# A change to a kernel

A Trainium2 kernel in raw Bass. Each change is traced through the code before it is run; then its result is given, and at the end why.

## The inputs

The reference program's inputs, by name, type and shape:

~~~text
x: float32 [4, 512, 256]
ctx_768: float32 [4, 1601, 192]
L0_attn_Wq: float32 [256, 256]
L0_attn_Wk: float32 [256, 256]
L0_attn_Wv: float32 [256, 256]
L0_attn_Wo: float32 [256, 256]
L0_attn_gamma: float32 [16]
L0_attn_beta: float32 [16]
L0_xattn_Wq: float32 [256, 512]
L0_xattn_Wk: float32 [192, 512]
L0_xattn_Wv: float32 [192, 512]
L0_xattn_Wo: float32 [512, 256]
L0_xattn_bo: float32 [256]
L0_ffn_gate_w: float32 [8, 256]
L0_ffn_w1: float32 [8, 512, 256]
L0_ffn_w2: float32 [8, 256, 512]
L0_ffn_w3: float32 [8, 512, 256]
~~~

## The kernel

This version passes the check below. Parts that the changes do not touch are left out, as marked.

~~~python
import concourse.bass as bass
from concourse import mybir
from contextlib import ExitStack
B, T, D = 4, 512, 256
P = 128
NT = T // P
KC = D // P
SH, SF = 16, 16
L, C = 1601, 192
XH, XD = 8, 64
INNER = XH * XD
E, FF = 8, 512
# ... lines 13 to 16 left out
PAIRS = XH // 2
NL = (L + P - 1) // P
LROWS = [min(P, L - P * j) for j in range(NL)]
TOP = 2
RW = D + 4
SLOTS_E = B * T
# ... lines 23 to 27 left out
BSTART = [0, 400, 800, L - BW]
BEDGE = [0, 402, 802, 1202, L]
NB = len(BSTART)
def decoder_layer(nc, x, xt, ctxt, wqkv, wo_s, gamma, beta, wq, wk, wv, wo_x, bo, gate, w1, w3, w2, out):
# ... lines 32 to 36 left out
    ctx = ExitStack()
    with ctx:
        def sem(name):
            return ctx.enter_context(nc.semaphore(name))
        def keep(name, shape, dt=f32):
            return ctx.enter_context(nc.sbuf_tensor(name, shape, dt))
        def stage_buffers(stack):
            return lambda name, shape, dt=f32: stack.enter_context(nc.sbuf_tensor(name, shape, dt))
# ... lines 45 to 53 left out
        PS = ctx.enter_context(nc.psum_tensor("PS", [P, 8, 512], f32))
        both = ExitStack()
# ... lines 56 to 93 left out
        mxp = sxx("mxp", [P, 2, 2, NT, NB])
# ... lines 95 to 100 left out
        first = ExitStack()
        c_first = stage_buffers(first)("c_first", [P, 2, L])
        first.close()
        NP = 4
        PX = sxx("PX", [P, NP, 2, T])
        def raw_context(b, k):
            return c_first[:, :, BEDGE[k]:BEDGE[k + 1]] if isinstance(b, int) and b == 0 \
# ... lines 108 to 111 left out
        V = sxx("V", [P, NL, INNER])
# ... lines 113 to 182 left out
        def bank(k, n=512, rows=P):
# ... lines 184 to 189 left out
        def split3(pe, o, lh, ll, rh, rl, first, last):
            pe.matmul(o, lh, rh, start=first, stop=False)
# ... lines 192 to 208 left out
            "cen_ok", "sq_ok", "var_ok", "sd_ok", "fn_ok", "nrm_ok", "gm_ok", "feat_ok"))
        g2_ok, feat2_ok = sem("g2_ok"), sem("feat2_ok")
        hi_ok, lo_ok = sem("hi_ok"), sem("lo_ok")
        tq_mm, tk_mm, qT_ok, kT_ok = sem("tq_mm"), sem("tk_mm"), sem("qT_ok"), sem("kT_ok")
        sc_mm, sqr_ok, mask_ok, av_mm = sem("sc_mm"), sem("sqr_ok"), sem("mask_ok"), sem("av_mm")
        osb_ok, ot_mm, y_ok, yt_mm, yh_ok, yl_ok = (sem(n) for n in (
            "osb_ok", "ot_mm", "y_ok", "yt_mm", "yh_ok", "yl_ok"))
        o_mm, res_ok = sem("o_mm"), sem("res_ok")
        lnv_ok, lnr_ok, x1_ok = sem("lnv_ok"), sem("lnr_ok"), sem("x1_ok")
        ld_bo = sem("ld_bo")
        xconst = sem("xconst")
        ld_c = [sem(f"ld_c{k}") for k in range(2)]
        c_hi, c_lo = sem("c_hi"), sem("c_lo")
        xs_ok, xb_ok = sem("xs_ok"), sem("xb_ok")
        misc_mm, misc_hi, misc_ok = sem("misc_mm"), sem("misc_hi"), sem("misc_ok")
        mx_mm, mx_ok, hmax_ok = sem("mx_mm"), sem("mx_ok"), sem("hmax_ok")
        st_mm, exp_ok, pv_mm = sem("st_mm"), sem("exp_ok"), sem("pv_mm")
        pa_ok, o_ok = sem("pa_ok"), sem("o_ok")
        rec_ok, head_ok, oh_ok, ol_ok = sem("rec_ok"), sem("head_ok"), sem("oh_ok"), sem("ol_ok")
        xln_ch, xlnv_ok, xlnr_ok, x2_ok = sem("xln_ch"), sem("xlnv_ok"), sem("xlnr_ok"), sem("x2_ok")
        ld_z = sem("ld_z")
        ld_g, ld_y = sem("ld_g"), [sem(f"ld_y{k}") for k in range(B)]
        y_begun = sem("y_begun")
        ld_e, w_ok = [sem(f"ld_e{k}") for k in range(2)], sem("w_ok")
        ld_d, w2_ok = [sem(f"ld_d{k}") for k in range(2)], sem("w2_ok")
        iota_ok, low_ok, tok_ok = sem("iota_ok"), sem("low_ok"), sem("tok_ok")
        rt_sh, rt_ex, route = (sem(n) for n in ("rt_sh", "rt_ex", "route"))
        taken_ok, slot_ok, sc_ok, tab_ok = (sem(n) for n in ("taken_ok", "slot_ok", "sc_ok", "tab_ok"))
        xb_in = [sem(f"xb_in{k}") for k in range(3)]
        y_sc = [sem(f"y_sc{k}") for k in range(3)]
        xt_mm, xc_ok, h1_mm, h3_mm, silu_ok, hm_ok = (sem(n) for n in (
            "xt_mm", "xc_ok", "h1_mm", "h3_mm", "silu_ok", "hm_ok"))
        hT_mm, hc_ok, dn_mm, ys_ok, goal_ch, goal_ok = (sem(n) for n in (
            "hT_mm", "hc_ok", "dn_mm", "ys_ok", "goal_ch", "goal_ok"))
        share_ok = sem("share_ok")
        fln_ch, flnv_ok, flnr_ok, x3_ok, st_out = (sem(n) for n in ("fln_ch", "flnv_ok", "flnr_ok", "x3_ok", "st_out"))
        flnp_ok = sem("flnp_ok")
        def filled_times(j):
            return 16 * (j // 3 + 1)
        U = NL * PAIRS
        NMX = NT * NB
        HQ = 2
        ADDS = NL - 1
        ROUTING = {(1, 6): [("ft", 0)], (1, 8): [("ft", 1)], (1, 10): [("gate",), ("choose", 0)],
                   (1, 11): [("choose", 1)], (1, 12): [("choose", 2)], (2, 0): [("choose", 3)], (2, 1): [("choose", 4)],
                   (2, 2): [("choose", 5)], (2, 4): [("expo",)], (2, 6): [("choose", 6)], (2, 8): [("choose", 7)],
                   (2, 12): [("ranks",), ("settle", 0)], (3, 2): [("settle", 1)], (3, 3): [("settle", 2)], (3, 4): [("settle", 3)],
                   (3, 6): [("settle", 4)], (3, 8): [("settle", 5)],
                   (3, 9): [("scatter", 0)], (3, 10): [("scatter", 1)], (3, 11): [("scatter", 2)], (3, 12): [("scatter", 3)]}
        LAST_ROUTING = {(1, 6): [("ft", 0)], (1, 8): [("ft", 1)], (1, 10): [("gate",), ("choose", 0)],
                        (1, 11): [("choose", 1)], (1, 12): [("choose", 2)], (2, 0): [("choose", 3), ("choose", 4)],
                        (2, 1): [("choose", 5)], (2, 2): [("expo",), ("choose", 6)], (2, 4): [("choose", 7)],
                        (2, 6): [("ranks",), ("settle", 0)], (2, 7): [("settle", 1)], (2, 8): [("settle", 2)],
                        (2, 9): [("settle", 3)], (2, 10): [("counts",), ("plan", 0), ("settle", 4)], (2, 11): [("settle", 5)],
                        (2, 12): [("plan", 1)], (3, 0): [("plan", 2), ("scatter", 0)], (3, 1): [("plan", 3), ("scatter", 1)],
                        (3, 2): [("scatter", 2)], (3, 3): [("plan", 4), ("scatter", 3)], (3, 4): [("plan", 5)],
                        (3, 5): [("plan", 6)], (3, 6): [("plan", 7)], (3, 10): [("load", 0), ("load", 1), ("load", 2)]}
        q3 = PAIRS - 1
        FINISH = {(0, 1): [("total", q3), ("hout", q3, 0)], (1, 0): [("hout", q3, 1)], (1, 1): [("omul", q3)], (2, 0): [("osplit", q3)],
                  (3, 0): [("wo", q3, 0)], (3, 1): [("wo", q3, 1)], (4, 0): [("stats",), ("rsqrt",)], (4, 1): [("norm",)],
                  (5, 1): [("ft", 0)], (6, 0): [("ft", 1)], (6, 1): [("gate",)] + [("choose", n) for n in range(3)],
                  (7, 0): [("expo",)] + [("choose", n) for n in range(3, 6)], (7, 1): [("choose", 6), ("choose", 7)],
                  (8, 0): [("ranks",), ("settle", 0)],
                  (8, 1): [("counts",), ("plan", 0), ("settle", 1), ("settle", 2)], (9, 0): [("settle", n) for n in range(3, 6)],
                  (9, 1): [("scatter", 0), ("plan", 1), ("plan", 2)], (10, 0): [("scatter", 1), ("plan", 3), ("plan", 4)],
                  (10, 1): [("scatter", 2), ("plan", 5), ("plan", 6)], (11, 0): [("scatter", 3), ("plan", 7), ("plan", 8)],
                  (11, 1): [("plan", 9), ("plan", 10)]}
        def early(p, j, first, more):
            steps = []
            if p >= 1 or not first:
                ob, op = (0, p - 1) if p >= 1 else (-1, PAIRS - 1)
                if j == 1:
                    steps += [(ob, ("ocopy", op)), (ob, ("total", op)), (ob, ("hout", op, 0))]
                if j == 3:
                    steps += [(ob, ("omul", op))]
                if j == 5:
                    steps += [(ob, ("osplit", op))]
                if p >= 1 and j in (7, 9):
                    steps += [(ob, ("wo", op, 0 if j == 7 else 1))]
            if p + 1 < PAIRS or more:
# ... lines 289 to 297 stand in the diff
            if p == 0 and first:
                steps += {9: [(0, ("self stats",))], 10: [(0, ("self rsqrt",))], 11: [(0, ("self norm",))]}.get(j, [])
            if p == 0 and not first:
                steps += {9: [(-1, ("stats",))], 10: [(-1, ("rsqrt",))], 11: [(-1, ("norm",))]}.get(j, [])
# ... lines 302 to 312 stand in the diff
                steps += [(1, ("ctx", 1))]
# ... lines 314 to 323 stand in the diff
                steps += [(1, ("v", 0))]
            return steps
        def maxima(p, j, more):
            if (p + 1 < PAIRS or more) and 3 <= j < 3 + NMX // 2:
                return [((p + 1) // PAIRS, ("max", (p + 1) % PAIRS, v)) for v in (2 * j - 6, 2 * j - 5)]
            return []
        def beside(p, j, first, more):
            return early(p, j, first, more) + late(p, j, first, more)
        PROLOGUE = [("xt", 0), ("xt", 1), ("q", 0)] + [("k", 0, k) for k in range(NB)] + [("v", 0)] \
            + [("max", 0, v) for v in range(NMX)] + [("mrow", 0)]
        MISC_KINDS = ("xt", "q", "k", "v", "mrow", "total", "wo", "ft", "gate", "ranks", "counts")
        ORDER = [(0, s) for s in PROLOGUE]
        for bb in range(B):
            ORDER += [(bb + d, s) for p in range(PAIRS) for j in range(NL) for d, s in beside(p, j, bb == 0, bb < B - 1)]
        ORDER += [(B - 1, s) for at in sorted(FINISH) for s in FINISH[at]]
        MISC = {bs: n for n, bs in enumerate(bs for bs in ORDER if bs[1][0] in MISC_KINDS)}
        HIGH = {bs: n for n, bs in enumerate(bs for bs in MISC if bs[1][0] in ("xt", "q", "k"))}
        def misc_bank(b, s):
            return 2 if isinstance(b, int) and b == 0 and s in PROLOGUE else 7
        def misc(b, s):
            return MISC[(b, s)]
        def highs(b, s):
            return HIGH[(b, s)]
        def before(b, p):
            return (b, p - 1) if p >= 1 else (b - 1, PAIRS - 1)
        def last_pair(b, p):
            return b == B - 1 and p == PAIRS - 1
        def added(b, p, t):
            return ADDS * (PAIRS * b + p) + max(t, 1)
        def turn_bank(j):
            return 5 if j == 0 else 4
        VALUES_LATER = {2: [0, 1], 4: [2, 3], 6: [4, 5], 8: [6, 7], 10: [8, 9], 11: [10]}
        BUFFER = (0, 2, 5)
        EARLY_MAX = 5
        def score_buffer(u):
            issued = (u - 1) % NL
            return BUFFER[1] if 3 <= issued <= 10 or issued in (1, 12) else BUFFER[0]
        def max_buffer(b, p, v):
            if isinstance(b, int) and b == 0 and p == 0:
                return BUFFER[0] if v < EARLY_MAX else BUFFER[(1, 2, 0)[(v - EARLY_MAX) % 3]]
            return BUFFER[2 * (v % 2)]
        USES = [(0, s, max_buffer(0, 0, s[2])) for s in PROLOGUE if s[0] == "max"] + [(0, ("scores", 0), score_buffer(0))]
        for bb in range(B):
            for u in range(U):
                if u + 1 < U or bb < B - 1:
                    USES.append((bb + (u + 1) // U, ("scores", (u + 1) % U), score_buffer((u + 1) % U)))
                USES += [(bb + d, s, max_buffer(bb + d, s[1], s[2])) for d, s in maxima(u // NL, u % NL, bb < B - 1)]
        LAST = {}
        for n, (bb, use, at) in enumerate(USES):
            earlier = [(eb, eu) for eb, eu, ea in USES[:n] if ea == at]
            LAST[(bb, use)] = earlier[-1] if earlier else None
        def buffer_read(eng, b, use):
            last = LAST[(b, use)]
            if last is None:
                return
            lb, lu = last
            if lu[0] == "scores":
                eng.wait_ge(exp_ok, U * lb + lu[1] + 1)
            else:
                eng.wait_ge(mx_ok, NMX * (PAIRS * lb + lu[1]) + lu[2] + 1)
        SLOTS = QUADS * NT
        def alongside(n, b):
            first, more = b == 0, b < B - 1
            rest = {0: [("back", 3), ("quad", 3)], 1: [("yt", 1)], 3: [("out", 0)],
                    4: [("out", 1)], 5: [("stats",)], 6: [("rsqrt",)], 8: [("norm",)]}
            own = {0: [("vs", 3)], 12: [("yt", 0)]}
            for g in range(QUADS - 1):
                if g >= 1:
                    own.setdefault(NT * g - 1, []).extend([("turn q", g + 1, 0), ("turn k", g + 1, 0)])
                own.setdefault(NT * g, []).extend([("turn q", g + 1, 1), ("turn k", g + 1, 1)])
                own.setdefault(NT * g + 6, []).extend([("back", g), ("quad", g)])
            ahead = {9: [("split", 0)], 10: [("split", 1)], 11: [("split", 2)], 12: [("split", 3), ("vs", 0)],
                     13: [("vs", 1), ("turn q", 0, 0), ("turn k", 0, 0)], 14: [("vs", 2), ("turn q", 0, 1), ("turn k", 0, 1)],
                     15: [("turn q", 1, 0), ("turn k", 1, 0)]}
            for i in range(NT):
                for after, kind in ((0, "project qk"), (1, "square"), (2, "variance"), (3, "deviation"), (4, "normalise"), (5, "affine")):
                    ahead.setdefault(2 * i + after, []).insert(0, (kind, i))
                ahead.setdefault((1, 2, 5, 6)[i], []).append(("project v", i))
                ahead.setdefault((1, 2, 5, 6)[i], []).append(("vcopy", i))
            if first:
                for k in range(4):
                    own.setdefault((1, 2, 4, 5)[k], []).append(("weights low", k))
            return ([(-1, s) for s in rest.get(n, []) if not first] + [(0, s) for s in own.get(n, [])]
                    + ([(1, s) for s in ahead.get(n, [])] if more else [])
# ... lines 408 to 413 left out
        def turn_at(b, g, q):
            return {(0, 0): (0, 1), (0, 1): (6, 7), (1, 0): (2, 0)}.get((g, q), (0, 1)) if b == 0 else (0, 1)
# ... lines 416 to 418 left out
        def others_first(steps):
            return [ds for ds in steps if ds[1][0] not in LATE] + [ds for ds in steps if ds[1][0] in LATE]
# ... lines 421 to 427 left out
        MEANWHILE = {n: [("ctx", n - 1)] for n in range(1, 1 + NB)}
# ... lines 429 to 434 left out
        HANDOVER += [("cross", ("max", 0, v)) for v in range(12, NMX)] + [("cross", ("mrow", 0))]
        def meanwhile(n, b):
            return MEANWHILE.get(n, []) if b == B - 1 else []
        def started(b, n, least):
            return n >= least or not (isinstance(b, int) and b == 0)
        block = ctx.enter_context(nc.Block())
        @block.sync
        def _(sp):
# ... lines 443 to 460 left out
            def context_in(b, k):
                if not (isinstance(b, int) and b == 0):
# ... lines 463 to 470 left out
            for k in range(NB):
# ... lines 472 to 486 left out
            for b in range(1, B):
                for k in range(NB):
                    context_in(b, k)
                results_begin(b - 1)
            sp.wait_ge(misc_mm, misc(B - 1, ("mrow", PAIRS - 1)) + 1)
# ... lines 492 to 523 left out
        def _(pool):
# ... lines 525 to 543 left out
            def attention(b, more):
# ... lines 545 to 572 left out
            def cross_step(b, s):
# ... lines 574 to 578 left out
                if s[0] == "xcopy":
                    xb = X[:, bass.ds(NT * b, NT), 0:D]
                    if b == 0:
                        pool.wait_ge(misc_mm, misc(0, ("xt", 1)) + 1)
# ... lines 583 to 602 left out
            def add(b, p, t):
                r, sums = LROWS[t], acc[:, p % 2, :, :]
                pool.wait_ge(exp_ok, U * b + NL * p + t + 1)
                if t == 1:
                    if started(b, p, 2):
                        pb, pp = before(*before(b, p))
                        pool.wait_ge(misc_mm, misc(pb, ("total", pp)) + 1)
                    ins = pool.tensor_tensor(sums, PX[:, (NL * p) % NP, :, :], PX[:, (NL * p + 1) % NP, :, :], ALU.add)
                else:
                    pool.wait_ge(pa_ok, added(b, p, t - 1))
                    ins = pool.tensor_tensor(sums[0:r], sums[0:r], PX[0:r, (NL * p + t) % NP, :, :], ALU.add)
                ins.then_inc(pa_ok, 1)
            def cross_attention(b, first, more):
                for p in range(PAIRS):
                    for j in range(NL):
                        if j >= 1 and not last_pair(b, p):
                            add(b, p, j)
                        for d, s in beside(p, j, first, more):
# ... lines 621 to 665 left out
            for j in range(NBLK):
                for s in FINISH.get((j, 0), []):
# ... lines 668 to 670 left out
                for s in FINISH.get((j, 1), []):
# ... lines 672 to 681 left out
        def _(act):
# ... lines 683 to 762 left out
            def attention(b, more):
                for n in range(SLOTS):
                    if n + 1 < SLOTS:
                        squared_scores(b, n + 1)
                    elif more:
# ... lines 768 to 784 left out
            def context_high(b, k):
# ... lines 786 to 793 left out
                if k == 0 and started(b, 0, 1):
                    act.wait_ge(misc_mm, misc(b - 1, ("k", PAIRS - 1, NB - 1)) + 1)
# ... lines 796 to 798 left out
            def cross_step(b, s):
                kind = s[0]
                if kind == "ctx":
# ... lines 802 to 806 left out
                if kind == "ocopy":
                    p = s[1]
                    act.wait_ge(pv_mm, U * b + NL * (p + 1))
# ... lines 810 to 812 left out
                if kind == "osplit":
                    p = s[1]
                    act.wait_ge(head_ok, PAIRS * b + p + 1)
                    if started(b, p, 1):
                        pb, pp = before(b, p)
                        act.wait_ge(misc_mm, misc(pb, ("wo", pp, 1)) + 1)
# ... lines 819 to 824 left out
                if kind not in ("xt", "q", "k", "v", "mrow", "total", "ft"):
                    return
                act.wait_ge(misc_mm, misc(b, s) + 1)
                if kind == "ft":
                    act.copy(xT[:, s[1], :], bank(misc_bank(b, s))).then_inc(misc_ok, 1)
# ... lines 830 to 836 left out
                if kind == "v":
                    r = LROWS[s[1]]
                    act.copy(V[0:r, s[1], :], bank(misc_bank(b, s), rows=r)).then_inc(misc_ok, 1)
                if kind == "mrow":
                    act.activation(MR[:, s[1] % 2, :], bank(misc_bank(b, s)), ACT.Copy, scale=-1.0).then_inc(misc_ok, 1)
                if kind == "total":
                    if started(b, s[1], 1):
                        act.wait_ge(rec_ok, HQ * (PAIRS * b + s[1]))
                    act.copy(total[:, :], bank(misc_bank(b, s))).then_inc(misc_ok, 1)
            def block_in(j):
# ... lines 847 to 855 left out
                first = act.value_load(table[0:1, 1, j:j + 1], min_val=0, max_val=E * SLOTS_E - P)
                act.dma_start(XB[:, j % 3, :], XG[bass.ds(first, P), :]).then_inc(xb_in[j % 3], 16)
            def exponent(b, u):
                p, j = u // NL, u % NL
                act.wait_ge(st_mm, U * b + u + 1)
                if started(b, u, NP):
                    act.wait_ge(pv_mm, U * b + u - NP + 1)
                    ob, ou = (b, u - NP) if u >= NP else (b - 1, u - NP + U)
                    act.wait_ge(pa_ok, added(ob, ou // NL, ou % NL))
# ... lines 865 to 867 left out
            def cross_attention(b, first, more):
                for p in range(PAIRS):
                    for j in range(NL):
                        u = NL * p + j
                        for d, s in early(p, j, first, more):
# ... lines 873 to 876 left out
                        elif more:
                            exponent(b + 1, 0)
                        for d, s in beside(p, j, first, more):
# ... lines 880 to 911 left out
            for j in range(NBLK):
# ... lines 913 to 915 left out
                for s in FINISH.get((j, 0), []):
# ... lines 917 to 921 left out
                for s in FINISH.get((j, 1), []):
# ... lines 923 to 931 left out
        def _(dve):
# ... lines 933 to 1087 left out
            def attention(b, more):
                for n in range(SLOTS):
                    steps = alongside(n, b)
                    if n % NT == NT - 1:
                        quad_out(b, n // NT)
                    for d, s in steps:
                        if s[0] not in LATE + ("x",):
                            step(b + d, s)
                    for d, s in steps:
# ... lines 1097 to 1118 left out
            def cross_statistics(b):
                for i in range(NT):
                    xi = X[:, bass.ds(NT * b + i, 1), 0:D].rearrange("p o d -> p (o d)")
                    hold(dve, misc_ok, misc(b, ("wo", PAIRS - 1, i // 2)) + 1)
# ... lines 1123 to 1136 left out
            def head_out(b, p, q):
                t = slice(T // HQ * q, T // HQ * (q + 1))
                if q == 0:
                    dve.wait_ge(misc_ok, misc(b, ("total", p)) + 1)
# ... lines 1141 to 1152 left out
            def choose(b, n):
                own, other = (wide(S8[:, :, :], [P, NT, E, E], axis) for axis in (3, 2))
                if n == 0:
                    dve.wait_ge(misc_mm, misc(b, ("gate",)) + 1)
                    dve.tensor_copy(S8[:, :, :], bank(7, NT * E).rearrange("p (t e) -> p t e", e=E)).then_inc(misc_ok, 1)
                if n == 1:
                    dve.wait_ge(misc_ok, misc(b, ("gate",)) + 1)
# ... lines 1160 to 1187 left out
            def settle(b, n):
# ... lines 1189 to 1191 left out
                if n == 0:
                    dve.wait_ge(misc_mm, misc(b, ("ranks",)) + 1)
                    dve.tensor_tensor(pos[:, :, :], bank(7, NT * E).rearrange("p (t e) -> p t e", e=E), region[:, :, :], ALU.add)\
                        .then_inc(misc_ok, 1)
                if n == 1:
                    dve.wait_ge(misc_ok, misc(b, ("ranks",)) + 1)
# ... lines 1198 to 1218 left out
            def plan(b, n):
# ... lines 1220 to 1225 left out
                if n == 0:
                    dve.wait_ge(misc_mm, misc(b, ("counts",)) + 1)
                    dve.tensor_copy(count[:, :], bank(7, E)).then_inc(misc_ok, 1)
                if n == 1:
                    dve.wait_ge(misc_ok, misc(b, ("counts",)) + 1)
# ... lines 1231 to 1288 left out
            def cross_step(b, s):
# ... lines 1290 to 1296 left out
                if kind == "ctx":
# ... lines 1298 to 1308 left out
                if kind == "max":
# ... lines 1310 to 1317 left out
                    if v == NMX - 1:
# ... lines 1319 to 1321 left out
                        if started(b, p, 2):
                            pb, pp = before(*before(b, p))
                            dve.wait_ge(misc_mm, misc(pb, ("mrow", pp)) + 1)
# ... lines 1325 to 1327 left out
                if kind == "xt":
                    dve.tensor_tensor(x1_l[:, s[1], :], bank(misc_bank(b, s)), as32(x1_h[:, s[1], :]), ALU.subtract).then_inc(misc_ok, 1)
                if kind == "q":
                    dve.tensor_tensor(QL[:, s[1] % 2, :], bank(misc_bank(b, s)), as32(QH[:, s[1] % 2, :]), ALU.subtract).then_inc(misc_ok, 1)
                if kind == "k":
                    lo, hi = BEDGE[s[2]], BEDGE[s[2] + 1]
                    dve.tensor_tensor(KL[:, s[1] % 2, lo:hi], PS[:, misc_bank(b, s), lo - BSTART[s[2]]:hi - BSTART[s[2]]],
                                      as32(KH[:, s[1] % 2, lo:hi]), ALU.subtract).then_inc(misc_ok, 1)
                if kind == "wo":
                    xi = X[:, bass.ds(NT * b + 2 * s[2], 2), 0:D]
                    dve.wait_ge(misc_mm, misc(b, s) + 1)
                    if s[1] >= 1:
                        dve.wait_ge(misc_ok, misc(b, ("wo", s[1] - 1, s[2])) + 1)
                    else:
                        dve.wait_ge(xb_ok, b + 1)
                    dve.tensor_tensor(xi, bank(7).rearrange("p (two d) -> p two d", two=2), xi, ALU.add).then_inc(misc_ok, 1)
            def add_last(t):
                b, p = B - 1, PAIRS - 1
                r, sums = LROWS[t], acc[:, p % 2, :, :]
                dve.wait_ge(exp_ok, U * b + NL * p + t + 1)
                if t == 1:
                    dve.wait_ge(pa_ok, ADDS * (PAIRS * b + p))
                    dve.wait_ge(misc_mm, misc(b, ("total", p - 2)) + 1)
                    ins = dve.tensor_tensor(sums, PX[:, (NL * p) % NP, :, :], PX[:, (NL * p + 1) % NP, :, :], ALU.add)
                else:
                    dve.wait_ge(pa_ok, added(b, p, t - 1))
                    ins = dve.tensor_tensor(sums[0:r], sums[0:r], PX[0:r, (NL * p + t) % NP, :, :], ALU.add)
                ins.then_inc(pa_ok, 1)
            def cross_attention(b, first, more):
                for p in range(PAIRS):
                    for j in range(NL):
                        for d, s in maxima(p, j, more) + beside(p, j, first, more):
# ... lines 1360 to 1400 left out
            for j in range(NBLK):
                for s in FINISH.get((j, 0), []):
# ... lines 1403 to 1408 left out
                for s in FINISH.get((j, 1), []):
# ... lines 1410 to 1428 left out
        def _(pe):
# ... lines 1430 to 1533 left out
            PE_STEPS = ("project qk", "project v", "turn q", "turn k", "back", "yt", "out")
            def attention(b, more):
                for n in range(SLOTS):
                    steps = [(d, s) for d, s in alongside(n, b) if s[0] in PE_STEPS]
                    half = (len(steps) + 1) // 2
                    others = [s for s in meanwhile(n, b) if s[0] != "ctx"]
                    for j in range(4):
                        if n + 1 < SLOTS:
                            score(b, n + 1, j)
                        elif more:
                            score(b + 1, 0, j)
                        if j == 1:
                            for d, s in steps[:half]:
# ... lines 1547 to 1551 left out
                    for d, s in steps[half:]:
# ... lines 1553 to 1564 left out
            def row_maxima(b, p, v):
                n, i, k, bk = NMX * (PAIRS * b + p) + v, v % NT, v // NT, max_buffer(b, p, v)
                if i == 0:
                    pe.wait_ge(misc_ok, misc(b, ("k", p, k)) + 1)
# ... lines 1569 to 1571 left out
                if b == 0 and p == 0 and v == EARLY_MAX:
                    pe.wait_ge(sqr_ok, 64 * B)
                    pe.wait_ge(misc_ok, misc(0, ("v", 0)) + 1)
# ... lines 1575 to 1579 left out
                                   KH[rows, p % 2, BSTART[k]:BSTART[k] + BW], start=True, stop=True)
                mm.then_inc(mx_mm, 1)
            def cross_step(b, s):
                kind = s[0]
                if kind == "max":
                    row_maxima(b, s[1], s[2])
                if kind not in MISC_KINDS:
                    return
                if not (isinstance(b, int) and misc(b, s) == 0):
                    pe.wait_ge(misc_ok, misc(b, s))
                at = misc_bank(b, s)
                bk = bank(at)
                if kind == "ft":
                    pe.wait_ge(x2_ok, NT * (b + 1) + 1)
                    for i in range(NT):
                        mm = pe.transpose(bk[:, P * i:P * i + P], X[:, NT * b + i, P * s[1]:P * s[1] + P], ident[:, :])
                if kind == "gate":
                    pe.wait_ge(ld_g, 16)
                    for i in range(NT):
                        for c in range(KC):
                            mm = pe.matmul(PS[:, 7, E * i:E * i + E], xT[:, c, P * i:P * i + P], G[:, c, :], start=(c == 0),
                                           stop=(c == KC - 1))
                if kind == "counts":
                    pe.wait_ge(taken_ok, 2 * b + 2)
                    for e in range(b + 1):
                        mm = pe.matmul(bank(7, E), ones[:, :], tally[:, e, :], start=(e == 0), stop=(e == b))
                if kind == "ranks":
                    pe.wait_ge(taken_ok, 2 * b + 1)
                    if b == 0:
                        pe.wait_ge(low_ok, 11)
                    te = taken[:, :, :].rearrange("p t e -> p (t e)")
                    mm = pe.matmul(bank(7, NT * E), upper[:, :], te, start=True, stop=False)
                    for d in range(1, NT):
                        mm = pe.matmul(PS[:, 7, E * d:NT * E], ones[:, :], te[:, 0:E * (NT - d)], start=False, stop=(b == 0 and d == NT - 1))
                    for e in range(b):
                        mm = pe.matmul(bank(7, NT * E), ones[:, :], tally[:, e, :].unsqueeze(1).broadcast_to([P, NT, E]),
                                       start=False, stop=(e == b - 1))
                if kind == "xt":
                    if b == 0:
                        pe.wait_ge(x1_ok, NT)
                        pe.wait_ge(sq_ok, NT * B)
                    else:
                        pe.wait_ge(xs_ok, b)
                    for i in range(NT):
                        rows = X[:, i, P * s[1]:P * s[1] + P] if b == 0 else xs[:, i, P * s[1]:P * s[1] + P]
                        mm = pe.transpose(bk[:, P * i:P * i + P], rows, ident[:, :])
                if kind == "q":
                    if b == 0 and s[1] == 0:
                        pe.wait_ge(w_lo, 7)
                    w = slice(P * s[1], P * s[1] + P)
                    for c in range(KC):
                        mm = split3(pe, bk, WQh[:, c, w], WQl[:, c, w], x1_h[:, c, :], x1_l[:, c, :],
                                    c == 0, c == KC - 1)
                if kind == "k":
                    pe.wait_ge(c_lo, 8 * b + 2 * s[2] + 2)
                    w = slice(P * s[1], P * s[1] + P)
                    cols = slice(BSTART[s[2]], BSTART[s[2]] + BW)
                    mm = context_product(bk[:, 0:BW], lambda wc: (WKh if wc[1] == "h" else WKl)[:, wc[0], w],
                                         lambda cc: cc[:, cols], True)
                if kind == "v":
                    r = LROWS[s[1]]
                    cols = slice(P * s[1], P * s[1] + r)
                    mm = context_product(bk[0:r, :], lambda cc: cc[:, cols],
                                         lambda wc: (WVh if wc[1] == "h" else WVl)[:, wc[0], :], False)
                if kind == "mrow":
                    if b == 0 and s[1] == 0:
                        pe.wait_ge(xconst, 2)
                    pe.wait_ge(hmax_ok, PAIRS * b + s[1] + 1)
                    for i in range(NT):
                        mm = pe.matmul(PS[:, at, P * i:P * i + P], mx[:, s[1] % 2, i, :], unit[:, :], start=True, stop=True)
                if kind == "total":
                    pe.wait_ge(pa_ok, added(b, s[1], NL - 1))
                    for half, rows in heads(s[1]):
                        mm = pe.matmul(PS[rows, 7, :], sum64[:, :], acc[:, s[1] % 2, half, :], start=True, stop=True)
                if kind == "wo":
                    pe.wait_ge(ol_ok, PAIRS * b + s[1] + 1)
                    for half in range(2):
                        t = slice(P * (2 * s[2] + half), P * (2 * s[2] + half) + P)
                        mm = split3(pe, bk[:, D * half:D * half + D], OHL[:, 0, t], OHL[:, 1, t], WOh[:, s[1], :], WOl[:, s[1], :],
                                    True, True)
# ... lines 1660 to 1670 stand in the diff
                mm.then_inc(st_mm, 1)
            def values_t(b, u):
                p, j = u // NL, u % NL
                if p == 0:
                    pe.wait_ge(misc_ok, misc(b, ("v", j)) + 1)
                pe.wait_ge(exp_ok, U * b + u + 1)
                if j == 0 and started(b, p, 1):
                    pe.wait_ge(o_ok, PAIRS * b + p)
                for half, rows in heads(p):
                    mm = pe.matmul(PS[rows, 4, :], V[0:LROWS[j], j, P * p + XD * half:P * p + XD * half + XD],
                                   PX[0:LROWS[j], u % NP, half, :], start=(j == 0), stop=(j == NL - 1))
                mm.then_inc(pv_mm, 1)
            def cross_attention(b, first, more):
                for p in range(PAIRS):
                    for j in range(NL):
                        u = NL * p + j
                        if u + 1 < U:
                            scores_t(b, u + 1)
                        elif more:
                            scores_t(b + 1, 0)
                        for d, s in maxima(p, j, more) + early(p, j, first, more):
                            cross_step(b + d, s)
                        if j == 0 and u >= 1:
                            values_t(b, u - 2)
                            values_t(b, u - 1)
                        elif j == 0 and not first:
                            values_t(b - 1, U - 2)
                            values_t(b - 1, U - 1)
                        elif last_pair(b, p) and j < NL - 1:
                            values_t(b, u - 1)
                        elif p >= 1 and not last_pair(b, p):
                            for t in VALUES_LATER.get(j, []):
                                values_t(b, NL * p + t)
                        elif 1 <= j < NL - 1:
                            values_t(b, u - 1)
                        for d, s in late(p, j, first, more):
                            cross_step(b + d, s)
            for s in OPENING:
                step(0, s)
            for j in range(4):
                score(0, 0, j)
            for b in range(B):
                attention(b, b < B - 1)
            for whose, s in HANDOVER:
                if whose == "self":
                    step(B - 1, s)
                else:
                    cross_step(0, s)
            pe.wait_ge(xconst, 6)
            scores_t(0, 0)
            step(B - 1, ("out", 1))
            pe.wait_ge(res_ok, 2 * B)
            cross_attention(0, True, True)
            for b in range(1, B - 1):
                cross_attention(b, False, True)
            cross_attention(B - 1, False, False)
            values_t(B - 1, U - 2)
            values_t(B - 1, U - 1)
            def block_turn(j):
                pe.wait_ge(xb_in[j % 3], filled_times(j))
                if j >= 1:
                    pe.wait_ge(xc_ok, j)
                if j == 1:
                    pe.wait_ge(o_ok, PAIRS * B)
                for c in range(KC):
                    mm = pe.transpose(PS[:, turn_bank(j), P * c:P * c + P], XB[:, j % 3, P * c:P * c + P], ident[:, :])
                mm.then_inc(xt_mm, 1)
            def up(j, m, e):
                if m == 0:
                    pe.wait_ge(w_ok, e + 1)
                    pe.wait_ge(xc_ok, j + 1)
                if j >= 2:
                    pe.wait_ge((silu_ok, hm_ok)[m], j - 1)
                for c in range(KC):
                    mm = pe.matmul(bank(2 * m + j % 2), XBT[:, j % 2, c, :], W13[:, bass.ds(e, 1), m, c, :].rearrange("p o n -> p (o n)"),
                                   start=(c == 0), stop=(c == KC - 1))
                mm.then_inc((h1_mm, h3_mm)[m], 1)
            def hidden_turn(j):
                pe.wait_ge(hm_ok, j + 1)
                if j >= 1:
# ... lines 1751 to 1766 left out
            for j in range(NBLK):
# ... lines 1768 to 1773 left out
                for s in FINISH.get((j, 0), []):
# ... lines 1775 to 1780 left out
                for s in FINISH.get((j, 1), []):
# ... lines 1782 to 1819 left out
~~~

## The check

Each version is built for the chip and then run in the instruction-level simulator with its race detector on. The run must end, and the outputs must be finite and agree with the reference within bounds. A version can fail by a data race, a semaphore race, a deadlock, NaN or inf, wrong values, a read of memory that it has not written, or a refusal by the build. The simulator fills memory that was never written with NaN and refuses most reads of bytes that still belong to an earlier tile. The race detector takes semaphore waits and drains, with what follows from them, as order. Queue order serves between TensorE's matmuls and transposes, except in the row-tile case below; on another engine it does not order a compute instruction's write after an earlier compute instruction's read, whatever the distance. It also counts as data races, when nothing orders them, two engines on one PSUM bank and 32-partition quadrant, reads included; two matmuls from different row tiles of one tiling mode into one bank and quadrant; and two Pool instructions in which different Q7 cores both read or both write the same 16 partitions, the cores being counted from each operand's start partition. A wait on an engine's compute instruction covers its earlier compute instructions. Most reads of SBUF or PSUM bytes last written under another tensor's name are refused, padding included.

## Change 1, to the kernel above

~~~diff
--- before.py
+++ after.py
@@ -289,9 +289,7 @@
                 nb, q = (p + 1) // PAIRS, (p + 1) % PAIRS
                 if j == 0:
                     steps += [(nb, ("q", q))]
-                if p >= 1 and 2 <= j < 2 + NB:
-                    steps += [(nb, ("k", q, j - 2))]
-                if p >= 1 and j == 11:
+                if j == 11:
                     steps += [(nb, ("mrow", q))]
             if (p >= 1 or not first) and j == 2:
                 steps += [(ob, ("hout", op, 1))]
@@ -302,11 +300,9 @@
             if p == PAIRS - 2 and more:
                 steps += {6: [(1, ("xcopy",))], 8: [(1, ("xt", 0))], 10: [(1, ("xt", 1))], 11: [(1, ("ctx", 0))]}.get(j, [])
             if p == PAIRS - 1 and more:
-                steps += {1: [(1, ("ctx", 2))], 2: [(1, ("ctx", 3))]}.get(j, [])
-            if p == 0 and (1 if first else 2) <= j < NL - 1:
+                steps += {0: [(1, ("ctx", 2))], 1: [(1, ("ctx", 3))]}.get(j, [])
+            if p == 0 and (1 if first else 2) <= j < NL - 2:
                 steps += [(0, ("v", j if j == 1 else j + 1))]
-            if p == 0 and j == 11:
-                steps += [(0, ("mrow", 1))]
             if not first:
                 steps += [(-1, s) for s in (ROUTING if more else LAST_ROUTING).get((p, j), [])]
             if p == PAIRS - 2 and j == NL - 1 and more:
@@ -314,10 +310,10 @@
             return steps
         def late(p, j, first, more):
             steps = []
-            if p == 0 and (1 if first else 0) <= j < 2:
+            if p == 0 and ((1 if first else 0) <= j < 2 or j == NL - 2):
                 steps += [(0, ("v", j + 1))]
-            if p == 0 and 2 <= j < 2 + NB:
-                steps += [(0, ("k", 1, j - 2))]
+            if (p + 1 < PAIRS or more) and 2 <= j < 2 + NB:
+                steps += [((p + 1) // PAIRS, ("k", (p + 1) % PAIRS, j - 2))]
             if p == 0 and not first and j in (7, 8):
                 steps += [(-1, ("wo", PAIRS - 1, j - 7))]
             if p == PAIRS - 1 and j == NL - 1 and more:
@@ -1660,11 +1656,14 @@
                 mm.then_inc(misc_mm, 1)
             def scores_t(b, u):
                 p, j = u // NL, u % NL
-                if j == 0:
+                shared = isinstance(b, int) and b == 0 and u == 0
+                if shared:
                     pe.wait_ge(misc_ok, misc(b, ("mrow", p)) + 1)
                 buffer_read(pe, b, ("scores", u))
                 keys, r = slice(P * j, P * j + LROWS[j]), LROWS[j]
                 for n, (k_, q_) in enumerate(((KH, QH), (KH, QL), (KL, QH), (one_row, MR))):
+                    if j == 0 and n == 3 and not shared:
+                        pe.wait_ge(misc_ok, misc(b, ("mrow", p)) + 1)
                     for half, rows in heads(p):
                         lhs = one_row[rows, 0:r] if k_ is one_row else k_[rows, p % 2, keys]
                         mm = pe.matmul(bank(score_buffer(u) + half, rows=r), lhs, q_[rows, p % 2, :], start=(n == 0), stop=(n == 3))
~~~

### Trace

1. The hunks in order.
 - `early`, first hunk: the K products of pairs p>=1 leave `early`; `("mrow", q)` now sits at j=11 for every p. Touches bank 7, `misc_mm`, `misc_ok`, KH/KL, MR.
 - `early`, second hunk: `ctx 2` and `ctx 3` move to j=0 and 1 of the last pair (`c_hi`, `c_lo`, raw context); the early V range ends at j=10; the separate `("mrow", 1)` line goes.
 - `late`: `v` also at j=11; K blocks for every pair at j=2..5.
 - `scores_t`: the `mrow` wait stays at the front only for b=0, u=0; at every other j=0 it moves before the n=3 matmuls. Touches score banks 2/3, MR, QH/QL, KH/KL.

2. Constants: NL=13, PAIRS=4, NB=4, NMX=16, U=52. Is every V tile still made exactly once?
 - First batch, p=0: `v 0` in the prologue. Early j=1 gives `v 1`, late j=1 gives `v 2`, early j=2..10 gives `v 3`..`v 11`, late j=11 gives `v 12`.
 - Later batches: `v 0` late at (3,12) of the batch before. Late j=0,1 give 1 and 2, early j=2..10 gives 3..11, late j=11 gives 12.
 - No gap and no duplicate key in `MISC`.

3. Is every K block and mrow made once?
 - `late` emits `((p + 1) // PAIRS, ("k", (p + 1) % PAIRS, j - 2))`. For p=0 this is `(0, ("k", 1, ..))`, as before. For p=1 and 2 it is pairs 2 and 3. For p=3 it is pair 0 of the next batch, only when `more`.
 - `mrow` at j=11 covers p=0 under the same guard `p + 1 < PAIRS or more`, so the removed line is replaced and not doubled. The last batch's p=3 emits neither.

4. Do the numbering and the issue order still agree? `ORDER` uses `beside`, which is early plus late. PE issues `maxima + early`, then values, then `late`; the misc kinds therefore go out in `MISC` order. `pe.wait_ge(misc_ok, misc(b, s))` makes the use of bank 7 serial. DVE walks `maxima + beside`. ACT walks `early`, the exponent, then `beside`. ACT's filters (lines 873-876, 880 on) are left out; `k` and `v` already occurred in both lists in the passing code, and `mrow` stays in `early`.

5. Does each maximum find its K block? `maxima` at j=3 gives v=0,1; j=4 gives 2,3; j=10 gives 14,15. The block is `v // NT`: block 0 at j=3, block 1 at 5, block 2 at 7, block 3 at 9. The K blocks are issued late at j=2, 3, 4, 5. Each precedes its reader on PE, and `pe.wait_ge(misc_ok, misc(b, ("k", p, k)) + 1)` orders the copies. At j=5, v=4 needs block 1, issued at j=3. Closed. The last maximum, at j=10, precedes mrow at j=11, which waits on `hmax_ok`.

6. Could the later K write meet an old reader of KH/KL? At pair p the write goes to half (p+1)%2, last read by pair p-1. Its last scores (j=12) were issued in slot (p-1, 11), before the K matmul on PE. ACT's copy waits `misc_mm` for that matmul, and a completion there covers PE's earlier instructions. DVE's subtract also reads KH; its wait on the high half is in a left-out line, unchanged. Block columns: while block 1 writes 402..801, the maxima of j=3,4 read block 0, from column 0 for BW columns. BW is in a left-out line, and p=0 already ran this very order with these columns.

7. Does the context arrive in time, without overwriting a live one? The next batch's `ctx 0..3` are at (2,11), (2,12), (3,0), (3,1). K blocks 0..3 of the next batch come at (3,2)..(3,5), waiting `c_lo` at `8 * b + 2 * s[2] + 2`. All context steps come before them, so no step waits for a later one on DVE or ACT.
 Overwriting: ACT at k=0 waits `misc_mm` for `("k", PAIRS - 1, NB - 1)` of the old batch, now issued late at (2,5), before (2,11). V products of the old batch ended in p=0. The SP refill waits are left out; the order of the four loads is unchanged.

8. Does `v 12` at late j=11 starve anything? `values_t(b, 12)` for p=0 is issued at (1,0) under `j == 0 and u >= 1`, after `v 12`. Values 11 goes with it. Trip by trip: PE slot (0,11) issues scores 12, mrow 1, values 10, v 12. ACT runs exponent 12, which needs values 8 from slot 9, then the mrow copy, then the v copy. Exponent 15 needs values 11 from PE slot (1,0), which needs exponents 11 and 12, both done earlier. No cycle.
 V's overwriting: the old batch's values 50 and 51 are issued in slot (0,0) before late `v 1`; the copies wait `misc_mm`. `v 12` comes far later.

9. Does moving values ahead of K in slots 2 and 4 deadlock? PE slot (p,2) issues scores 3, early, values 0 and 1, then k 0. Values need exponents 0 and 1, run in ACT slots (p-1,12) and (p,0). ACT slot 2 runs exponent 3, whose PX slot was freed by values 12 of the old pair at (p,0), then the K copy. PE slot 3 then meets the maxima wait, satisfied by those copies. Slot 4 repeats with values 2 and 3. Closed.

10. `scores_t` at j=0, first case b=0, u=0: `misc_bank` puts the prologue mrow in bank 2, and `score_buffer(0)` has issued=(0-1)%13=12, hence BUFFER[1]=2. The first matmul would overwrite mrow before ACT reads it, but `shared` keeps the front wait. Closed.

11. Other j=0 cases, such as u=13: issued=12, so banks 2 and 3. The previous use of BUFFER[1] is u=11 (issued 10), and `buffer_read` waits its `exp_ok`. mrow is now in bank 7, so no misc reader shares the score banks. For u=0 of a later batch the buffer and the preceding u=50 (issued 49%13=10) give the same pattern.

12. What else did the front wait order? n=0..2 read KH, QH, QL and KL. PE has already passed `misc_ok >= misc(mrow)` before issuing mrow in slot 11, and q and all four K blocks number below it; the row maxima also waited on block 3. Their splits are therefore ordered. MR is read only at n=3, after the new wait. The condition `j == 0 and n == 3` fires before both halves. For j>=1 PE has already passed that wait at j=0 of the pair.

13. Can the wait inside the accumulation group hurt? PE issues nothing else in between, so neither bank sees another `start`. By the Trainium skill's PSUM page, a group is disturbed by another first matmul in its bank and quadrant; none occurs. ACT reads only after `st_mm`, raised on the last matmul. Mrow's copy comes in ACT's slot 11, before exponent 13 in slot 12, so ACT does not wait on the scores it is to release.

14. Row tiles: half 0 goes to bank 2 and half 1 to bank 3, so the two head row groups never share a bank, with or without the pause. K products stay on bank 7, evacuated before each next use by the `misc_ok` wait.

15. Weighing: no printed line yields a fault. The riskiest new access is the early start of the j=0 scores. It closes by `if shared:` for bank 2, by `pe.wait_ge(misc_ok, misc(b, s))` before mrow for the K and Q splits, and by the n=3 wait for MR. Residual doubt lies in ACT's left-out filters and SP's context loads. The forecast is a pass.

Verdict before the run: it passes the check (chance of passing: 88 in 100).

### Result

The version passed the check.

## Why change 1 passed

A near version failed with a data race:

~~~text
PsumBankConflict: PSUM bank conflict (core 0): Activation READ(PS) and the earlier PE WRITE(PS) both use PSUM bank 2, partitions 0-31, and nothing orders them: the earlier instruction is PE instruction #1216 and engine Activation is only synchronized with PE instructions through #1215.
Prior Instruction I-10445 :  PE Matmult wait:S[mx_ok]>=15 out=[dt.float32@PS_set+1024:[[4096, 128], [1, 512]]] in=[dt.float32r@QH_set:[[1024, 64], [1, 512]], dt.float32r@KH_set:[[3202, 64], [1, 128]]] start_tensor_calc=True stop_tensor_calc=False tile_size=(64, 128) tile_position=(0, 0) 
[cut]
~~~

From that version to this one:

~~~diff
--- before.py
+++ after.py
@@ -1657,8 +1657,11 @@
             def scores_t(b, u):
                 p, j = u // NL, u % NL
+                shared = isinstance(b, int) and b == 0 and u == 0
+                if shared:
+                    pe.wait_ge(misc_ok, misc(b, ("mrow", p)) + 1)
                 buffer_read(pe, b, ("scores", u))
                 keys, r = slice(P * j, P * j + LROWS[j]), LROWS[j]
                 for n, (k_, q_) in enumerate(((KH, QH), (KH, QL), (KL, QH), (one_row, MR))):
-                    if j == 0 and n == 3:
+                    if j == 0 and n == 3 and not shared:
                         pe.wait_ge(misc_ok, misc(b, ("mrow", p)) + 1)
                     for half, rows in heads(p):
~~~

The delicate place is the first score tile, b=0, u=0. `misc_bank` puts prologue steps in bank 2, so ACT reads the first `mrow` product there. `score_buffer(0)` gives issued = (0-1) % 13 = 12, hence `BUFFER[1]`, bank 2 again. The first score matmul therefore overwrites the bank that ACT's `mrow` copy reads.

`buffer_read` does not cover this: it follows only `max` and `scores` uses. The line that does is `pe.wait_ge(misc_ok, misc(b, ("mrow", p)) + 1)` under `if shared:`, ahead of all the matmuls.

The near version lacked that branch and waited only at n == 3, after the n=0..2 matmuls had been issued. Its message names an Activation read of `PS` and a PE matmul writing bank 2, partitions 0-31, from 128 columns of KH and 512 of QH with `stop_tensor_calc=False`, which fits a `scores_t` n=0 matmul; the reading instruction is cut, but PE had already waited for every earlier misc copy before it issued `mrow`, so the repair's wait adds only the `mrow` copy, and with it the version passes. The repairing diff adds exactly the early wait.

For other pairs `misc_bank` gives 7, so the late wait needs to protect only `MR`, read at n == 3. The deciding rule, from the check and the PSUM skill page, is that two engines on one bank and quadrant must be ordered, reads included.

On a chip. No chip run of this version is shown, and a pass in the simulator leaves that open.

The trace in hindsight. The forecast was right. Step 10 decided it: it found bank 2 shared by the prologue `mrow` and the u=0 scores and closed it with the `shared` wait, the place where the near version failed.

Step 8 holds on a recount: exponents 11 and 12 fall in ACT slots 10 and 11, exponent 15 falls in slot 14, and it needs values 11, since 15-4=11.

Steps 4, 6 and 7 rested on left-out lines: ACT's filters, DVE's high-half wait, BW and the context refills. The pass settles those doubts for the simulator.

To carry over. When a wait is moved later into a group of matmuls, check for each first use whether it also guarded the PSUM bank being overwritten, including prologue steps that use a different bank.
